# A change to a kernel

A Trainium2 kernel in raw Bass. Each change is traced through the code before it is run; then its result is given, and at the end why.

## The inputs

From the reference program:

~~~python
kernel_name = 'mk_xattn_ffn_d2_seqx_r4_1d689b'
~~~

The reference program's inputs, by name, type and shape:

~~~text
x: float32 [4, 1024, 256]
ctx_1024: float32 [4, 77, 256]
mask_BxSxS2_ff0: float32 [4, 1024, 77]
L0_xattn_Wq: float32 [256, 256]
L0_xattn_bq: float32 [256]
L0_xattn_Wk: float32 [256, 256]
L0_xattn_bk: float32 [256]
L0_xattn_Wv: float32 [256, 256]
L0_xattn_bv: float32 [256]
L0_xattn_Wo: float32 [256, 256]
L0_xattn_bo: float32 [256]
L0_ffn_proj_w: float32 [6, 256]
L0_ffn_anchors: float32 [6, 6]
L0_ffn_routing_temp: float32 []
L0_ffn_w1: float32 [6, 256, 128]
L0_ffn_w2: float32 [6, 128, 256]
L1_xattn_w_q: float32 [256, 256]
L1_xattn_w_kv: float32 [256, 32]
L1_xattn_w_concat: float32 [256, 256]
L1_ffn_w1: float32 [256, 1024]
L1_ffn_b1: float32 [1024]
L1_ffn_w2: float32 [1024, 256]
L1_ffn_b2: float32 [256]
~~~

## The kernel

This version passes the check below. Parts that the changes do not touch are left out, as marked.

~~~python
import concourse.bass as bass
from concourse import mybir
from contextlib import ExitStack
F32 = mybir.dt.float32
F32R = mybir.dt.float32r
I32 = mybir.dt.int32
ALU = mybir.AluOpType
ACT = mybir.ActivationFunctionType
AX = mybir.AxisListType
B, S, D = 4, 1024, 256
T = 77
H, DH = 16, 16
P = 128
# ... lines 14 to 20 stand in the diff
F = 1024
FC = F // P
EPS = 1e-5
TO_256TH = 1.5 * 2.0 ** 15
SEGMENT = 0.25
SEG_BITS = 63
def need(eng, sem, value):
    if isinstance(value, int) and value <= 0:
        return
    eng.wait_ge(sem, value)
class Chain:
    def __init__(self, eng, sem, per_block):
        self.eng, self.sem, self.per, self.n, self.base = eng, sem, per_block, 0, 0
    def block(self, g):
        self.resume(g, 0)
    def resume(self, g, n):
        self.base, self.n = g * self.per, n
    def put(self, ins):
        ins.then_inc(self.sem, 1)
        self.n += 1
    def wait(self):
        self.eng.wait_ge(self.sem, self.base + self.n)
def fill(nc, pool, cleared, fills):
# ... lines 44 to 59 stand in the diff
        self.nc, self.x, self.ident, self.ps_t = nc, x, ident, ps_t
        self.xn = sb(name + "xn", [P, NT, D], F32)
        self.stats = sb(name + "stats", [P, NT, 6], F32)
        self.mv = sb(name + "mv", [P, NT, 2], F32)
# ... lines 64 to 67 left out
        self.xh = sb(name + "xh", [P, slots, C, N], F32R)
        self.xl = sb(name + "xl", [P, slots, C, N], F32R)
# ... lines 70 to 77 left out
    def moments(self, dve, chain, n):
# ... lines 79 to 88 left out
        nc.vector.tensor_scalar(self.var[:], self.mv[:, :, 1:2], EPS, None, ALU.add).then_inc(self.var_ready, 1)
# ... lines 90 to 92 left out
    def invert(self, pool, n):
        pool.wait_ge(self.var_ready, n + 1)
        self.nc.gpsimd.tensor_tensor(self.rstd[:], self.var[:], self.minus_half[:], ALU.pow).then_inc(self.rstd_ready, 1)
    def norm(self, dve, n):
        need(dve, self.turned, C * n)
        dve.wait_ge(self.rstd_ready, n + 1)
        for t in range(NT):
            tile = self.x[:, bass.ds(n * NT + t, 1), :]
            last = self.nc.vector.tensor_scalar(self.xn[:, t:t + 1, :], tile, self.mv[:, t, 0:1], self.rstd[:, t, :],
                                                ALU.subtract, ALU.mult)
        last.then_inc(self.normed, 1)
    def turn(self, pe, n, c):
        for t in range(NT):
            last = self.nc.tensor.transpose(self.ps_t[c][:, t * P:(t + 1) * P],
                                            self.xn[:, t, c * P:(c + 1) * P], self.ident[:, :])
        last.then_inc(self.turned, 1)
    def lead(self, act, n, slot, c):
        act.wait_ge(self.turned, C * n + c + 1)
        self.nc.scalar.activation(self.xh[:, slot % self.slots, c, :], self.ps_t[c][:, :], ACT.Copy).then_inc(self.xh_ready, 1)
    def rest(self, dve, n, slot, c):
        dve.wait_ge(self.xh_ready, C * n + c + 1)
        self.nc.vector.tensor_tensor(self.xl[:, slot % self.slots, c, :], self.ps_t[c][:, :],
                                     self.xh[:, slot % self.slots, c, :].bitcast(F32), ALU.subtract).then_inc(self.xl_ready, 1)
    def project(self, out, wh, wl, cols, slot):
        ops = [(w[:, c, cols], x[:, slot % self.slots, c, :]) for c in range(C) for w, x in
               ((wh, self.xh), (wl, self.xh), (wh, self.xl))]
        for k, (w, x) in enumerate(ops):
            last = self.nc.tensor.matmul(out, w, x, start=(k == 0), stop=(k == len(ops) - 1))
        return last
def attention(nc, x, ident, ps, name, mask, ctx_t, wq, wk, wv, wo, bq, bk, bv, bo, headsel, minus, ident4):
    with ExitStack() as stack:
        def sb(n, shape, dt):
            return stack.enter_context(nc.sbuf_tensor(name + n, shape, dt))
        def sem(n):
            return stack.enter_context(nc.semaphore(name + n))
        W, X, SC, NUM, DEN = ps[0:2], ps[2:4], ps[4:6], ps[6], ps[7]
        cm = Common(nc, sb, sem, "", x, ident, W, 1)
        cols = sb("cols", [P, 2, C], F32)
        wqh, wql = sb("wqh", [P, C, D], F32R), sb("wql", [P, C, D], F32R)
        woh, wol = sb("woh", [P, C, D], F32R), sb("wol", [P, C, D], F32R)
# ... lines 133 to 155 stand in the diff
            ctx = sb1("ctx", [P, C, B * T], F32)
            wraw = [sb1(f"wraw{i}", [P, C, D], F32) for i in range(4)]
            rows = sb1("rows", [1, 2, D], F32)
            hsel = sb1("hsel", [P, HC], F32)
            msel = sb1("msel", [P, 2], F32)
# ... lines 161 to 171 stand in the diff
        kt_ready = sem("kt_ready")
        k_stacked = sem("k_stacked")
        k_stacked_a = sem("k_stacked_a")
        kst_ready = sem("kst_ready")
# ... lines 176 to 178 left out
        ql_ready = sem("ql_ready")
        max_scores = sem("max_scores")
        max_taken = sem("max_taken")
        mt_done = sem("mt_done")
        mt_ready = sem("mt_ready")
        stacked = [sem(f"stacked{c}") for c in range(C)]
        scores = sem("scores")
# ... lines 186 to 191 stand in the diff
        out_done = sem("out_done")
        added = sem("added")
        setup_chain = sem("setup_chain")
# ... lines 195 to 201 stand in the diff
        def _(sp):
            loads = [(ctx[:], ctx_t.rearrange("(c p) n -> p c n", p=P)), (hsel[:], headsel), (msel[:], minus)]
            loads += [(wraw[i][:], w.rearrange("(c p) n -> p c n", p=P)) for i, w in enumerate((wk, wv, wq, wo))]
            if mask is not None:
                sp.wait_ge(cleared, 2)
                loads += [(rows[:, 0, :], bv), (rows[:, 1, :], bo), (cols[:, 0, :], bq), (cols[:, 1, :], bk),
                          (id4f[:], ident4)]
            for dst, src in loads:
# ... lines 210 to 218 stand in the diff
                sp.wait_ge(qh_ready, C * n + c + 1)
                for pair in range(PAIRS):
                    for k in range(2):
                        sp.dma_start(qst[32 * k:32 * k + 32, slot, c * PAIRS + pair, :].bitcast(F32),
                                     qh[32 * pair:32 * pair + 32, c, :].bitcast(F32)).then_inc(stacked[c], 16)
                sp.wait_ge(ql_ready, C * n + c + 1)
                for pair in range(PAIRS):
                    sp.dma_start(qst[64:96, slot, c * PAIRS + pair, :].bitcast(F32),
                                 ql[32 * pair:32 * pair + 32, c, :].bitcast(F32)).then_inc(stacked[c], 16)
            def stack_maxima(n, slot):
                sp.wait_ge(mt_ready, n + 1)
                for c in range(C):
                    for par in range(2):
# ... lines 232 to 280 stand in the diff
            for c in range(1, C):
                for h in range(HC):
                    r = slice(32 * (h // 2), 32 * (h // 2) + 32)
                    for k, part in enumerate((kh, kl, kh)):
                        last = nc.scalar.activation(kall[32 * k:32 * k + 32, c * HC + h, :], part[r, c, :].bitcast(F32),
                                                    ACT.Copy, scale=hsel[r, h:h + 1])
            last.then_inc(k_stacked_a, 1)
            def leading(n, c):
                act.wait_ge(q_done, C * n + c + 1)
                need(act, stacked[c], STACK_INC * n)
                nc.scalar.activation(qh[:, c, :], W[c][:, :], ACT.Identity,
                                     bias=cols[:, 0, c:c + 1]).then_inc(qh_ready, 1)
            def maxima(n):
# ... lines 294 to 317 stand in the diff
            def done():
                chain.wait()
            dve.wait_ge(loaded, 16 * (12 if mask is not None else 7))
            dve.wait_ge(cleared, FILLS)
# ... lines 322 to 325 left out
            if mask is not None:
# ... lines 327 to 347 left out
            for h in range(HC):
                r = slice(32 * (h // 2), 32 * (h // 2) + 32)
                for k, part in enumerate((kh, kl, kh)):
                    nc.vector.tensor_scalar(kall[32 * k:32 * k + 32, h, :], part[r, 0, :].bitcast(F32), hsel[r, h:h + 1], None,
                                            ALU.mult)
            for c in range(C):
                for h in range(HC):
                    nc.vector.tensor_scalar(kblk[:, c, :, h, :], kh[:, c, :].bitcast(F32).rearrange("p (b t) -> p b t", b=B),
                                            hsel[:, h:h + 1], None, ALU.mult)
            for b in range(B):
# ... lines 358 to 369 stand in the diff
                dve.wait_ge(qh_ready, C * n + c + 1)
                need(dve, stacked[c], STACK_INC * n)
                nc.vector.scalar_tensor_tensor(ql[:, c, :], W[c][:, :], cols[:, 0, c:c + 1],
                                               qh[:, c, :].bitcast(F32),
                                               ALU.add, ALU.subtract).then_inc(ql_ready, 1)
            def take_maxima(n, units):
                for u in units:
                    dve.wait_ge(max_scores, 16 * n + u + 1)
                    if u == 0:
                        need(dve, mt_done, n)
                    nc.vector.reduce_max(mx[:, u // 4, 4 * (u % 4):4 * (u % 4) + 4],
# ... lines 381 to 386 stand in the diff
                nc.vector.tensor_tensor(o[:], NUM[:, :], rden[:], ALU.mult).then_inc(o_ready, 1)
                dve.wait_ge(o_ready, C * g + c + 1)
                need(dve, out_done, 2 * g)
                tail.put(nc.vector.tensor_copy(oh[:, c, :], o[:]))
                tail.wait()
                nc.vector.tensor_tensor(ol[:, c, :], o[:], oh[:, c, :].bitcast(F32), ALU.subtract).then_inc(ol_ready, 1)
            def add(g):
                for k in range(2):
                    dve.wait_ge(out_done, 2 * g + k + 1)
                    tiles = x[:, bass.ds(g * NT + 2 * k, 2), :]
# ... lines 397 to 429 stand in the diff
            pe.wait_ge(cleared, FILLS)
            for c in range(C):
                for k in range(C):
                    last = nc.tensor.matmul(W[c][:, 0:B * T], wraw[0][:, k, c * P:(c + 1) * P], ctx[:, k, :],
                                            start=(k == 0), stop=(k == C - 1))
                last.then_inc(kv_done, 1)
            for b in range(B):
                out = (X + SC)[b][0:T, 0:D]
                for k in range(C):
                    nc.tensor.matmul(out, ctx[:, k, b * T:(b + 1) * T], wraw[1][:, k, :], start=(k == 0), stop=False)
                nc.tensor.matmul(out, ones_row[:, :], rows[:, 0, :], start=False, stop=True).then_inc(kv_done, 1)
            pe.wait_ge(split, 1)
# ... lines 442 to 451 stand in the diff
                cm.project(W[c][:, :], wqh, wql, slice(c * P, (c + 1) * P), 0).then_inc(q_done, 1)
# ... lines 453 to 459 stand in the diff
                last = nc.tensor.matmul(bank, qh[:, c, tile], keys, start=True, stop=(mask is None))
                if mask is not None:
                    pe.wait_ge(mask_ready, 2 * n + 1)
                    last = nc.tensor.matmul(bank, mh[:, slot, tile], id4[:, :], start=False, stop=True)
# ... lines 464 to 479 stand in the diff
                                        start=True, stop=(mask is None))
                if mask is not None:
                    pe.wait_ge(mask_ready, 2 * (g + 1))
                    nc.tensor.matmul(out, id4[:, 0:T], mh[:, parity, :], start=False, stop=False)
                    last = nc.tensor.matmul(out, id4[:, 0:T], ml[:, parity, :], start=False, stop=True)
                last.then_inc(scores, 1)
            def weigh(g, batch, group):
                c, par = divmod(group, 2)
                if group == 0:
                    pe.wait_ge(vst_ready, batch + 1)
                if par == 0:
                    need(pe, o_ready, C * g + c)
                pe.wait_ge(probs, H * g + 4 * (group + 1))
                for bank in (NUM, DEN):
                    for k in range(4):
                        w = vst[:, 0, c * PAIRS + k, par, :] if bank is NUM else ones2[:, par, :]
                        last = nc.tensor.matmul(bank[32 * k:32 * k + 32, :], w, pt[:, group % 2, k, :],
                                                start=(par == 0), stop=(par == 1))
# ... lines 498 to 508 stand in the diff
                    for c in range(C):
                        for a, w in ((oh, woh), (oh, wol), (ol, woh)):
# ... lines 511 to 541 stand in the diff
            return stack.enter_context(nc.sbuf_tensor("moe_" + n, shape, dt))
        def sem(n):
            return stack.enter_context(nc.semaphore("moe_" + n))
        W, HID, OUT, RZ, RD = ps[0:2], ps[2:4], ps[4:6], ps[6], ps[7]
        cm = Common(nc, sb, sem, "", x, ident, W, 2)
# ... lines 547 to 564 left out
        cleared = sem("cleared")
# ... lines 566 to 578 left out
        added = sem("added")
        setup_chain = sem("setup_chain")
        r_chain = sem("r_chain")
        block = stack.enter_context(nc.Block())
        @block.sync
        def _(sp):
            for dst, src in ((w1raw[:], w1.rearrange("(c p) n -> p c n", p=P)), (w2raw[:], w2),
                             (projf[:], proj_t.rearrange("(c p) n -> p c n", p=P)), (anchors[:], anchors_t),
                             (tempc[:], temp)):
                sp.dma_start(dst, src).then_inc(loaded, 16)
        @block.gpsimd
        def _(pool):
# ... lines 591 to 593 left out
            def step(g, parity, batch):
                if not is_last(g):
                    cm.invert(pool, g + 1)
                if not is_last(g):
                    power(g + 1)
# ... lines 599 to 604 left out
        def _(act):
# ... lines 606 to 615 left out
            def step(g, parity, batch):
                for e in range(E):
                    gelu(g, e)
                    if e in (2, 3) and not is_last(g):
                        cm.lead(act, g + 1, 1 - parity, e - 2)
                    if e == 4 and not is_last(g):
                        squash(g + 1)
# ... lines 623 to 627 left out
        def _(dve):
            setup = Chain(dve, setup_chain, 0)
            ln = Chain(dve, cm.ln_chain, 2 * NT)
# ... lines 631 to 644 left out
            dve.wait_ge(cleared, 2)
# ... lines 646 to 675 left out
            def rest(g, e):
                dve.wait_ge(hh_ready, E * g + e + 1)
                need(dve, out_done, 2 * (E * g + e - 1))
                nc.vector.tensor_tensor(hl[:, e % 2, :], h[:, e % 2, :], hh[:, e % 2, :].bitcast(F32),
                                        ALU.subtract).then_inc(hl_ready, 1)
            def add(g, slot, e):
                for k in range(2):
                    dve.wait_ge(out_done, 2 * (E * g + e) + k + 1)
                    need(dve, added, 2 * (E * g + e) + k - 1)
                    for t in range(2):
                        tile = x[:, bass.ds(g * NT + 2 * k + t, 1), :]
                        part = OUT[k][:, t * D:(t + 1) * D].rearrange("p (t d) -> p t d", t=1)
                        last = nc.vector.scalar_tensor_tensor(tile, part, weight[:, slot, 2 * k + t, e:e + 1], tile,
                                                              ALU.mult, ALU.add)
                    last.then_inc(added, 1)
            def step(g, parity, batch):
# ... lines 692 to 713 left out
        def _(pe):
            def turn(n, c):
                pe.wait_ge(cm.normed, n + 1)
                need(pe, cm.xl_ready, C * (n - 1) + c + 1)
                cm.turn(pe, n, c)
            def project(n, slot):
                pe.wait_ge(cm.xl_ready, C * (n + 1))
                need(pe, q_ready, n)
                cm.project(RZ[0:E, :], ph, pl, slice(0, E), slot).then_inc(z_done, 1)
            def compare(n):
                pe.wait_ge(q_ready, n + 1)
                need(pe, logit_ready, n)
                for t in range(NT):
                    last = nc.tensor.matmul(RD[:, t * E:(t + 1) * E], q[:, t * P:(t + 1) * P], anchors[:, :],
                                            start=True, stop=True)
                last.then_inc(dot_done, 1)
            def hidden(g, parity, e):
                pe.wait_ge(cm.xl_ready, C * (g + 1))
                need(pe, hh_ready, E * g + e - 1)
                cm.project(HID[e % 2][:, :], w1h, w1l, slice(e * DE, (e + 1) * DE), parity).then_inc(hid_done, 1)
            def output(g, e):
                pe.wait_ge(hl_ready, E * g + e + 1)
                for k in range(2):
                    need(pe, added, 2 * (E * g + e - 1) + k + 1)
                    for t in range(2):
                        tile = slice((2 * k + t) * P, (2 * k + t + 1) * P)
                        for j, (a, w) in enumerate(((hh, w2h), (hh, w2l), (hl, w2h))):
                            last = nc.tensor.matmul(OUT[k][:, t * D:(t + 1) * D], a[:, e % 2, tile], w[:, e, :],
                                                    start=(j == 0), stop=(j == 2))
                    last.then_inc(out_done, 1)
            def step(g, parity, batch):
# ... lines 745 to 761 left out
def mlp(nc, x, ident, ps, w1, b1, w2, b2, out):
    with ExitStack() as stack:
        def sb(n, shape, dt):
            return stack.enter_context(nc.sbuf_tensor("mlp_" + n, shape, dt))
        def sem(n):
            return stack.enter_context(nc.semaphore("mlp_" + n))
        W, HID, OUT = ps[0:2], ps[2:4], ps[4:8]
        cm = Common(nc, sb, sem, "", x, ident, W, 2)
# ... lines 770 to 788 left out
        cleared = sem("cleared")
# ... lines 790 to 802 left out
        added = sem("added")
        stored = sem("stored")
        setup_chain = sem("setup_chain")
        block = stack.enter_context(nc.Block())
# ... lines 807 to 811 left out
        def _(sp):
            for dst, src in ((w1raw[:], w1.rearrange("(c p) n -> p c n", p=P)), (w2raw[:], w2), (b1c[:], b1), (b2f[:], b2)):
                sp.dma_start(dst, src).then_inc(loaded, 16)
            def store(g, parity, batch):
                start = at(sp, g * NT)
                sp.wait_ge(added, 2 * (g + 1))
                sp.dma_start(out[:, bass.ds(start, NT), :], x[:, bass.ds(start, NT), :]).then_inc(stored, 16)
            run_steps(sp, store)
            sp.wait_ge(stored, 16 * BLOCKS)
        @block.gpsimd
        def _(pool):
# ... lines 823 to 827 left out
            def step(g, parity, batch):
                for c in range(FC):
                    k = g * FC + c
                    pool.wait_ge(g_ready, k + 1)
                    need(pool, part_ready, k - 1)
                    nc.gpsimd.tensor_tensor(rise[:, c % 2, :], g1[:, c % R, :], g0[:, c % R, :],
                                            ALU.subtract).then_inc(rise_ready, 1)
                    if c == 1 and not is_last(g):
                        cm.invert(pool, g + 1)
            run_steps(pool, step)
        @block.scalar
        def _(act):
            act.wait_ge(cleared, 2)
# ... lines 841 to 846 left out
            def leading(k, c):
                act.wait_ge(y_ready, k + 1)
                need(act, yl_ready, k - 1)
                nc.scalar.activation(yr[:, c % 2, :], y[:, c % 2, :], ACT.Copy, bias=TO_256TH).then_inc(yr_ready, 1)
                act.wait_ge(yr_ready, k + 1)
                need(act, used, k - R + 1)
                nc.scalar.activation(yh[:, c % R, :], yr[:, c % 2, :], ACT.Identity,
                                     bias=shift[:, 0:1]).then_inc(yh_ready, 1)
            def round_output(g, parity):
                act.wait_ge(used, FC * (g + 1))
                need(act, added, 2 * g)
                for k in range(2):
                    nc.scalar.activation(r[:, k, :, :].rearrange("p t d -> p (t d)"), OUT[2 * parity + k][:, :],
                                         ACT.Copy, bias=TO_256TH).then_inc(r_ready, 1)
            def step(g, parity, batch):
                for c in range(FC):
                    gelus(g * FC + c, c)
                    mid = chunks(g, c, MID)
                    if mid:
                        leading(*mid)
                    if c == USE + 1 and not (isinstance(g, int) and g == 0):
                        round_output(g - 1, 1 - parity)
                    if c in (5, 6) and not is_last(g):
                        cm.lead(act, g + 1, 1 - parity, c - 5)
# ... lines 871 to 877 left out
        def _(dve):
            setup = Chain(dve, setup_chain, 0)
            ln = Chain(dve, cm.ln_chain, 2 * NT)
# ... lines 881 to 883 left out
            dve.wait_ge(cleared, 6)
# ... lines 885 to 896 left out
            def early(k, c):
                dve.wait_ge(hid_done, k + 1)
                nc.vector.tensor_scalar(v[:, c % 2, :], HID[c % 2][:, :], b1c[:, c:c + 1], TO_256TH, ALU.add,
                                        ALU.add).then_inc(v_ready, 1)
# ... lines 901 to 907 left out
            def interpolate(k, c):
# ... lines 909 to 913 left out
                nc.vector.tensor_tensor(y[:, c % 2, :], part[:, c % 2, :], g0[:, c % R, :],
                                        ALU.add).then_inc(y_ready, 1)
            def rest(k, c):
                dve.wait_ge(yh_ready, k + 1)
                need(dve, used, k - R + 1)
                nc.vector.scalar_tensor_tensor(yl[:, c % R, :], yr[:, c % 2, :], TO_256TH,
                                               yh[:, c % R, :].bitcast(F32),
                                               ALU.subtract, ALU.subtract).then_inc(yl_ready, 1)
            def add(g):
                for k in range(2):
                    dve.wait_ge(r_ready, 2 * g + k + 1)
                    tiles = x[:, bass.ds(g * NT + 2 * k, 2), :]
                    nc.vector.scalar_tensor_tensor(tiles, r[:, k, :, :], TO_256TH, tiles, ALU.subtract,
                                                   ALU.add).then_inc(added, 1)
            def step(g, parity, batch):
# ... lines 929 to 951 left out
        def _(pe):
            def turn(n, c):
                pe.wait_ge(cm.normed, n + 1)
                need(pe, cm.xl_ready, C * (n - 1) + c + 1)
                cm.turn(pe, n, c)
            def hidden(k, g, parity, c):
                pe.wait_ge(cm.xl_ready, C * (g + 1))
                need(pe, v_ready, k - 1)
                cm.project(HID[c % 2][:, :], w1h, w1l, slice(c * P, (c + 1) * P), parity).then_inc(hid_done, 1)
            def output(k, g, slot, c):
# ... lines 962 to 967 left out
                for t in range(NT):
                    for a, w in ((yh, w2h), (yh, w2l), (yl, w2h)):
                        last = nc.tensor.matmul(OUT[2 * slot + t // 2][:, t % 2 * D:(t % 2 + 1) * D],
                                                a[:, c % R, t * P:(t + 1) * P], w[:, c, :], start=False,
                                                stop=(c == FC - 1 and t % 2 == 1 and a is yl))
                last.then_inc(used, 1)
            def step(g, parity, batch):
                for c in range(FC):
                    hidden(g * FC + c, g, parity, c)
                    use = chunks(g, c, USE)
                    if use:
                        output(use[0], g if c >= USE else g - 1, parity if c >= USE else 1 - parity, use[1])
                    if c in (4, 5) and not is_last(g):
                        turn(g + 1, c - 4)
# ... lines 982 to 988 left out
def build(nc, x_in, ctx_t, mask_t, a, ident_in, headsel, minus, ident4, out):
    with ExitStack() as stack:
        x = stack.enter_context(nc.sbuf_tensor("x", [P, BLOCKS * NT, D], F32))
        ident = stack.enter_context(nc.sbuf_tensor("ident", [P, P], F32))
        ps = [stack.enter_context(nc.psum_tensor(f"bank{i}", [P, N], F32)) for i in range(8)]
        x_loaded = stack.enter_context(nc.semaphore("x_loaded"))
        with nc.Block() as block:
            @block.sync
            def _(sp):
                sp.dma_start(ident[:], ident_in).then_inc(x_loaded, 16)
                for b in range(B):
                    tiles = slice(b * 2 * NT, (b + 1) * 2 * NT)
                    sp.dma_start(x[:, tiles, :], x_in[:, tiles, :]).then_inc(x_loaded, 16)
                sp.wait_ge(x_loaded, 16 * (B + 1))
# ... lines 1003 to 1008 left out
def kernel(x, ctx_1024, mask_BxSxS2_ff0, L0_xattn_Wq, L0_xattn_bq, L0_xattn_Wk, L0_xattn_bk, L0_xattn_Wv, L0_xattn_bv,
# ... lines 1010 to 1016 left out
    def column(a):
        return arr(np.asarray(a).reshape(-1, P).T)
    w_kv = np.asarray(L1_xattn_w_kv)
    partition = np.arange(P)
    minus = np.zeros((P, 2), np.float32)
    minus[96, 0] = minus[97, 1] = -1.0
    named = {
        "x": arr(np.asarray(x).reshape(BLOCKS * NT, P, D).transpose(1, 0, 2)),
        "ctx": arr(np.asarray(ctx_1024).reshape(B * T, D).T),
        "mask": arr(np.asarray(mask_BxSxS2_ff0).reshape(B * S, T).T),
# ... lines 1027 to 1033 stand in the diff
        "wv0": arr(np.asarray(L0_xattn_Wv).T), "wo0": arr(np.asarray(L0_xattn_Wo).T),
        "bq0": column(L0_xattn_bq), "bk0": column(L0_xattn_bk),
        "bv0": arr(L0_xattn_bv).reshape(1, D), "bo0": arr(L0_xattn_bo).reshape(1, D),
        "proj": arr(np.asarray(L0_ffn_proj_w).T), "anchors": arr(np.asarray(L0_ffn_anchors).T),
        "temp": arr(np.broadcast_to(np.asarray(L0_ffn_routing_temp).reshape(1, 1), (P, 1))),
        "moe_w1": arr(np.asarray(L0_ffn_w1).transpose(1, 0, 2).reshape(D, E * DE)),
        "moe_w2": arr(np.asarray(L0_ffn_w2).transpose(1, 0, 2)),
        "wq1": arr(L1_xattn_w_q), "wk1": arr(np.tile(w_kv[:, :DH], (1, H))), "wv1": arr(np.tile(w_kv[:, DH:], (1, H))),
# ... lines 1042 to 1053 left out
~~~

## The check

Each version is built for the chip and then run in the instruction-level simulator with its race detector on. The run must end, and the outputs must be finite and agree with the reference within bounds. A version can fail by a data race, a semaphore race, a deadlock, NaN or inf, wrong values, a read of memory that it has not written, or a refusal by the build. The simulator fills memory that was never written with NaN and refuses most reads of bytes that still belong to an earlier tile.

## Change 1, to the kernel above

~~~diff
--- before.py
+++ after.py
@@ -14,7 +14,6 @@
 N = 512
 NT = N // P
 BLOCKS = B * S // N
-LOOPS = (BLOCKS - 2) // 2
 C = D // P
 HC = H // C
 E, DE = 6, 128
@@ -44,16 +43,20 @@
     for n, (ap, value) in enumerate(fills):
         nc.gpsimd.memset(ap, value).then_inc(cleared, 1)
         pool.wait_ge(cleared, n + 1)
-def run_steps(eng, step):
+def run_steps(eng, step, ahead=1):
+    trips = (BLOCKS - 1 - ahead) // 2
     step(0, 0, 0)
-    with eng.Fori(0, LOOPS) as it:
+    with eng.Fori(0, trips) as it:
         step(it * 2 + 1, 1, it)
         step(it * 2 + 2, 0, it + 1)
-    step(BLOCKS - 1, 1, B - 1)
+    for g in range(2 * trips + 1, BLOCKS):
+        step(g, g % 2, g // 2)
 def at(eng, place):
     return place if isinstance(place, int) else eng.snap(place)
+def exists(g):
+    return not isinstance(g, int) or 0 <= g < BLOCKS
 def is_last(g):
-    return isinstance(g, int) and g == BLOCKS - 1
+    return not exists(g + 1)
 class Common:
     def __init__(self, nc, sb, sem, name, x, ident, ps_t, slots):
         self.slots = slots
@@ -133,23 +136,23 @@
         kblk = sb("kblk", [P, C, B, HC, T], F32R)
         kall = sb("kall", [P, H, B * T], F32R)
         kst = sb("kst", [P, H, T], F32R)
-        vall = sb("vall", [T, B, H // 2, 2, 32], F32)
-        vst = sb("vst", [T, 1, H // 2, 2, 32], F32)
-        ones2 = sb("ones2", [T, 2, 32], F32)
+        vall = sb("vall", [P, B, H // 2, 2, 32], F32)
+        vst = sb("vst", [P, 1, H // 2, 2, 32], F32)
+        ones2 = sb("ones2", [P, 2, 32], F32)
         bias = sb("bias", [64, 2, D], F32R)
         ones64f, ones64 = sb("ones64f", [64, P], F32), sb("ones64", [64, P], F32R)
         qh, ql = sb("qh", [P, C, N], F32R), sb("ql", [P, C, N], F32R)
         mx = sb("mx", [P, NT, H], F32)
         mt = sb("mt", [H, N], F32R)
-        pt = sb("pt", [T, 2, 4, N], F32)
+        pt = sb("pt", [P, 2, 4, N], F32)
         rden = sb("rden", [P, N], F32)
         o = sb("o", [P, N], F32)
         oh, ol = sb("oh", [P, C, N], F32R), sb("ol", [P, C, N], F32R)
         if mask is not None:
             mraw = sb("mraw", [T, 2, N], F32)
             zero = sb("zero", [T, 1], F32)
-            mh, ml = sb("mh", [T, 2, N], F32R), sb("ml", [T, 2, N], F32R)
-            id4 = sb("id4", [T, 4 * T], F32R)
+            mh, ml = sb("mh", [P, 2, N], F32R), sb("ml", [P, 2, N], F32R)
+            id4 = sb("id4", [P, 4 * T], F32R)
         with ExitStack() as setup:
             def sb1(n, shape, dt):
                 return setup.enter_context(nc.sbuf_tensor(name + n, shape, dt))
@@ -161,11 +164,11 @@
             ones_row = sb1("ones_row", [1, T], F32)
             kt = sb1("kt", [P, C, B * T], F32)
             kh, kl = sb1("kh", [P, C, B * T], F32R), sb1("kl", [P, C, B * T], F32R)
-            id4f = sb1("id4f", [T, 4 * T], F32)
+            id4f = sb1("id4f", [P, 4 * T], F32)
         qst = sb("qst", [P, 2, H // 2, N], F32R)
         loaded = sem("loaded")
         cleared = sem("cleared")
-        mask_in = sem("mask_in")
+        mask_in = [sem(f"mask_in{i}") for i in range(2)]
         mask_ready = sem("mask_ready")
         split = sem("split")
         kv_done = sem("kv_done")
@@ -186,6 +189,7 @@
         probs = sem("probs")
         pv_group = sem("pv_group")
         qst_clear = sem("qst_clear")
+        pt_clear = sem("pt_clear")
         o_ready = sem("o_ready")
         oh_ready = sem("oh_ready")
         ol_ready = sem("ol_ready")
@@ -195,7 +199,7 @@
         b_chain = sem("b_chain")
         PAIRS = HC // 2
         COPIES = 3
-        FILLS = 13 if mask is not None else 12
+        FILLS = 15 if mask is not None else 12
         STACK_INC = 16 * (COPIES * PAIRS + 2)
         block = stack.enter_context(nc.Block())
         @block.sync
@@ -210,9 +214,7 @@
                 sp.dma_start(dst, src).then_inc(loaded, 16)
             def load_mask(n, slot):
                 if mask is not None:
-                    start = at(sp, n * N)
-                    need(sp, mask_ready, 2 * (n - 1))
-                    sp.dma_start(mraw[:, slot, :], mask[:, bass.ds(start, N)]).then_inc(mask_in, 16)
+                    sp.dma_start(mraw[:, slot, :], mask[:, bass.ds(n * N, N)]).then_inc(mask_in[slot], 16)
             def stack_queries(n, slot, c):
                 if c == 0:
                     need(sp, scores, H * (n - 1))
@@ -232,49 +234,55 @@
                         sp.dma_start(qst[96 + par:97 + par, slot, c * PAIRS:(c + 1) * PAIRS, :].bitcast(F32),
                                      mt[c * HC + par:(c + 1) * HC:2, :].bitcast(F32)).then_inc(stacked[c], 16)
             def prepare(n, slot):
-                load_mask(n, slot)
                 for c in range(C):
                     stack_queries(n, slot, c)
                 stack_maxima(n, slot)
             def step(g, parity, batch):
-                if not is_last(g):
+                if exists(g + 1):
                     prepare(g + 1, 1 - parity)
+                if exists(g + 2):
+                    load_mask(g + 2, parity)
+            for n in range(2):
+                load_mask(n, n)
             sp.wait_ge(qst_clear, 1)
             prepare(0, 0)
-            run_steps(sp, step)
+            run_steps(sp, step, ahead=2)
         @block.gpsimd
         def _(pool):
             cm.constants(pool)
             fills = [(cols[:], 0.0), (rows[:], 0.0), (ones_row[:], 1.0), (ones64f[:], 0.0), (kall[:].bitcast(F32), 0.0),
-                     (vall[:], 0.0), (ones2[:], 0.0), (ones2[:, 0, 0:DH], 1.0), (ones2[:, 1, DH:32], 1.0),
+                     (vall[:], 0.0), (ones2[:], 0.0), (ones2[0:T, 0, 0:DH], 1.0), (ones2[0:T, 1, DH:32], 1.0),
                      (bias[:].bitcast(F32), 0.0), (ones64f[0:1, :], 1.0), (ones64f[32:33, :], 1.0)]
-            fill(nc, pool, cleared, fills + ([(zero[:], 0.0)] if mask is not None else []))
+            fill(nc, pool, cleared, fills + ([(zero[:], 0.0), (mh[64:P, :, :].bitcast(F32), 0.0), (ml[64:P, :, :].bitcast(F32), 0.0)]
+                                              if mask is not None else []))
             pool.wait_ge(k_stacked, 1)
             pool.wait_ge(k_stacked_a, 1)
             pool.wait_ge(split, 1)
             nc.gpsimd.memset(qst[:].bitcast(F32), 0.0).then_inc(qst_clear, 1)
             def values(b):
                 nc.gpsimd.tensor_copy(vst[:], vall[:, bass.ds(b, 1), :, :, :]).then_inc(vst_ready, 1)
-            def mask_parts(n, slot):
+            def mask_parts(n, slot, batch):
                 if mask is not None:
-                    pool.wait_ge(mask_in, 16 * (n + 1))
+                    pool.wait_ge(mask_in[slot], 16 * (batch + 1))
                     need(pool, scores, H * (n - 1))
-                    nc.gpsimd.tensor_tensor(mh[:, slot, :], mraw[:, slot, :], zero[:].to_broadcast([T, N]),
+                    nc.gpsimd.tensor_tensor(mh[0:T, slot, :], mraw[:, slot, :], zero[:].to_broadcast([T, N]),
                                             ALU.add).then_inc(mask_ready, 1)
                     pool.wait_ge(mask_ready, 2 * n + 1)
-                    nc.gpsimd.tensor_tensor(ml[:, slot, :], mraw[:, slot, :], mh[:, slot, :].bitcast(F32),
+                    nc.gpsimd.tensor_tensor(ml[0:T, slot, :], mraw[:, slot, :], mh[0:T, slot, :].bitcast(F32),
                                             ALU.subtract).then_inc(mask_ready, 1)
             def step(g, parity, batch):
-                if not is_last(g):
-                    cm.invert(pool, g + 1)
-                    mask_parts(g + 1, 1 - parity)
-                    if parity == 1:
-                        pool.wait_ge(pv_group, 4 * (g + 1))
-                        values(batch + 1)
+                if exists(g + 1):
+                    mask_parts(g + 1, 1 - parity, batch + 1 if parity else batch)
+                if exists(g + 2):
+                    cm.invert(pool, g + 2)
+                if parity == 0 and exists(g - 1):
+                    pool.wait_ge(pv_group, 4 * g)
+                    values(batch)
             values(0)
             cm.invert(pool, 0)
-            mask_parts(0, 0)
-            run_steps(pool, step)
+            mask_parts(0, 0, 0)
+            cm.invert(pool, 1)
+            run_steps(pool, step, ahead=2)
         @block.scalar
         def _(act):
             act.wait_ge(kt_ready, 1)
@@ -294,24 +302,29 @@
                 act.wait_ge(mt_done, n + 1)
                 need(act, stacked[0], STACK_INC * n)
                 need(act, stacked[1], STACK_INC * n)
-                nc.scalar.activation(mt[:], W[0][0:H, :], ACT.Copy).then_inc(mt_ready, 1)
+                nc.scalar.activation(mt[:], X[0][0:H, :], ACT.Copy).then_inc(mt_ready, 1)
             def exp(g, h):
                 act.wait_ge(scores, H * g + h + 1)
                 need(act, pv_group, 4 * g + h // 4 - 1)
-                nc.scalar.activation(pt[:, h // 4 % 2, h % 4, :], SC[h % 2][0:T, :], ACT.Exp).then_inc(probs, 1)
-            def prepare(n, after=None):
-                work = {3: lambda: cm.lead(act, n, 0, 0), 5: lambda: cm.lead(act, n, 0, 1),
-                        8: lambda: leading(n, 0), 9: lambda: leading(n, 1), 15: lambda: maxima(n)}
-                for k, w in work.items():
-                    if after is None or k == after:
-                        w()
+                nc.scalar.activation(pt[0:T, h // 4 % 2, h % 4, :], SC[h % 2][0:T, :], ACT.Exp).then_inc(probs, 1)
             def step(g, parity, batch):
                 for h in range(H):
                     exp(g, h)
-                    if not is_last(g):
-                        prepare(g + 1, h)
-            prepare(0)
-            run_steps(act, step)
+                    if h < C and exists(g + 1):
+                        leading(g + 1, h)
+                    if h in (8, 9) and exists(g + 2):
+                        cm.lead(act, g + 2, 0, h - 8)
+                    if h == 12 and exists(g + 1):
+                        maxima(g + 1)
+            for c in range(C):
+                cm.lead(act, 0, 0, c)
+            for c in range(C):
+                leading(0, c)
+            for c in range(C):
+                cm.lead(act, 1, 0, c)
+            maxima(0)
+            act.wait_ge(pt_clear, 1)
+            run_steps(act, step, ahead=2)
         @block.vector
         def _(dve):
             chain = Chain(dve, setup_chain, 0)
@@ -358,12 +371,13 @@
                 dve.wait_ge(kv_done, C + b + 1)
                 v = (X + SC)[b][0:T, 0:D].rearrange("t (g q d) -> t g q d", q=2, d=DH)
                 for par in range(2):
-                    last = nc.vector.tensor_copy(vall[:, b, :, par, par * DH:(par + 1) * DH], v[:, :, par, :])
+                    last = nc.vector.tensor_copy(vall[0:T, b, :, par, par * DH:(par + 1) * DH], v[:, :, par, :])
             last.then_inc(k_stacked, 1)
             dve.wait_ge(k_stacked, 1)
             dve.wait_ge(k_stacked_a, 1)
-            def keys(b):
-                nc.vector.tensor_copy(kst[:], kall[:, :, bass.ds(b * T, T)].bitcast(F32)).then_inc(kst_ready, 1)
+            def keys(b, c):
+                heads = slice(c * HC, (c + 1) * HC)
+                nc.vector.tensor_copy(kst[:, heads, :], kall[:, heads, bass.ds(b * T, T)].bitcast(F32)).then_inc(kst_ready, 1)
             ln = Chain(dve, cm.ln_chain, 2 * NT)
             tail = Chain(dve, b_chain, 2 * C)
             def rest(n, c):
@@ -381,6 +395,7 @@
                                          X[u % 2][:, 0:4 * T].rearrange("p (h t) -> p h t", h=4),
                                          AX.X).then_inc(max_taken, 1)
             def quotient(g, c):
+                tail.resume(g, C * c)
                 dve.wait_ge(pv_group, 4 * g + 2 * (c + 1))
                 tail.put(nc.vector.reciprocal(rden[:], DEN[:, :]))
                 tail.wait()
@@ -397,33 +412,50 @@
                     nc.vector.tensor_tensor(tiles, tiles, W[k][:, :].rearrange("p (t d) -> p t d", t=2),
                                             ALU.add).then_inc(added, 1)
             def step(g, parity, batch):
-                tail.block(g)
-                n = g + 1
-                if not is_last(g):
-                    cm.moments(dve, ln, n)
-                    cm.norm(dve, n)
-                    cm.rest(dve, n, 0, 0)
-                    cm.rest(dve, n, 0, 1)
+                n, m = g + 1, g + 2
+                if exists(m):
+                    cm.moments(dve, ln, m)
+                if exists(g - 1):
+                    quotient(g - 1, 1)
+                if exists(n):
                     rest(n, 0)
                     rest(n, 1)
-                    take_maxima(n, range(8))
+                if exists(m):
+                    cm.norm(dve, m)
+                if exists(n):
+                    take_maxima(n, range(0, 6))
+                if exists(g - 1):
+                    add(g - 1)
+                if exists(n):
+                    take_maxima(n, range(6, 14))
+                if exists(m):
+                    cm.rest(dve, m, 0, 0)
+                if exists(n):
+                    take_maxima(n, range(14, 16))
+                if exists(m):
+                    cm.rest(dve, m, 0, 1)
                 quotient(g, 0)
-                if not is_last(g):
-                    take_maxima(n, range(8, 16))
-                quotient(g, 1)
-                if parity == 1 and not is_last(g):
-                    dve.wait_ge(scores, H * (g + 1))
-                    keys(batch + 1)
-                add(g)
-            keys(0)
+                if parity == 1 and exists(n):
+                    for c in range(C):
+                        dve.wait_ge(scores, H * g + HC * (c + 1))
+                        keys(batch + 1, c)
+            nc.vector.memset(pt[64:P, :, :, :], 0.0).then_inc(pt_clear, 1)
+            for c in range(C):
+                keys(0, c)
             cm.moments(dve, ln, 0)
             cm.norm(dve, 0)
             for c in range(C):
                 cm.rest(dve, 0, 0, c)
             for c in range(C):
                 rest(0, c)
+            cm.moments(dve, ln, 1)
+            cm.norm(dve, 1)
+            for c in range(C):
+                cm.rest(dve, 1, 0, c)
             take_maxima(0, range(16))
-            run_steps(dve, step)
+            run_steps(dve, step, ahead=2)
+            quotient(BLOCKS - 1, 1)
+            add(BLOCKS - 1)
         @block.tensor
         def _(pe):
             pe.wait_ge(loaded, 16 * (12 if mask is not None else 7))
@@ -442,10 +474,8 @@
             pe.wait_ge(k_stacked, 1)
             def turn(n, c):
                 pe.wait_ge(cm.normed, n + 1)
-                if c == 0:
-                    need(pe, mt_ready, n)
-                need(pe, ql_ready, C * n)
-                need(pe, added, 2 * (n - 2) + c + 1)
+                need(pe, ql_ready, C * (n - 1) + c + 1)
+                need(pe, added, 2 * (n - 3) + c + 1)
                 cm.turn(pe, n, c)
             def queries(n, c):
                 pe.wait_ge(cm.xl_ready, C * n + C)
@@ -453,7 +483,10 @@
             def max_unit(n, slot, batch, u):
                 t, c, half = u // 4, u % 4 // 2, u % 2
                 pe.wait_ge(qh_ready, C * n + c + 1)
-                need(pe, max_taken, 16 * n + u - 1)
+                if u == 0:
+                    need(pe, mt_ready, n)
+                else:
+                    need(pe, max_taken, 16 * n + u - 1)
                 bank = X[u % 2][:, 0:4 * T]
                 tile = slice(t * P, (t + 1) * P)
                 keys = kblk[:, c, bass.ds(batch, 1), 4 * half:4 * half + 4, :]
@@ -464,16 +497,15 @@
                 last.then_inc(max_scores, 1)
             def turn_maxima(n):
                 pe.wait_ge(max_taken, 16 * (n + 1))
-                pe.wait_ge(ql_ready, C * n + 1)
                 for t in range(NT):
-                    last = nc.tensor.transpose(W[0][0:H, t * P:(t + 1) * P], mx[:, t, :], ident[:, :])
+                    last = nc.tensor.transpose(X[0][0:H, t * P:(t + 1) * P], mx[:, t, :], ident[:, :])
                 last.then_inc(mt_done, 1)
             def score(g, parity, batch, i):
                 c, par, k = i // HC, i // 4 % 2, i % 4
                 if i % HC == 0:
                     pe.wait_ge(stacked[c], STACK_INC * (g + 1))
-                if i == 0:
-                    pe.wait_ge(kst_ready, batch + 1)
+                if i % HC == 0:
+                    pe.wait_ge(kst_ready, C * batch + c + 1)
                 need(pe, probs, H * g + i - 1)
                 out = SC[i % 2][0:T, :]
                 last = nc.tensor.matmul(out, kst[:, c * HC + 2 * k + par, :], qst[:, parity, c * PAIRS + k, :],
@@ -498,11 +530,10 @@
                 last.then_inc(pv_group, 1)
             def output(g, k):
                 pe.wait_ge(ol_ready, C * (g + 1))
-                n = g if is_last(g) else g + 1
-                if k == 0:
-                    pe.wait_ge(mt_ready, n + 1)
-                pe.wait_ge(ql_ready, C * (n + 1))
-                need(pe, added, 2 * (g - 1) + k + 1)
+                if exists(g + 2):
+                    pe.wait_ge(ql_ready, C * (g + 2) + k + 1)
+                else:
+                    pe.wait_ge(added, 2 * (g - 1) + k + 1)
                 nc.tensor.matmul(W[k][:, :], ones64[:, :], bias[:].rearrange("r k d -> r (k d)"), start=True, stop=False)
                 for t in range(2):
                     tile = slice((2 * k + t) * P, (2 * k + t + 1) * P)
@@ -511,31 +542,39 @@
                             last = nc.tensor.matmul(W[k][:, t * D:(t + 1) * D], a[:, c, tile], w[:, c, :], start=False,
                                                     stop=(t == 1 and c == C - 1 and a is ol))
                 last.then_inc(out_done, 1)
-            def prepare(n, slot, batch):
-                yield 1, lambda: turn(n, 0)
-                yield 3, lambda: turn(n, 1)
-                yield 6, lambda: queries(n, 0)
-                yield 7, lambda: queries(n, 1)
-                for u in range(16):
-                    yield 8 + u // 2, lambda u=u: max_unit(n, slot, batch, u)
-            def step(g, parity, batch):
-                beside = [] if is_last(g) else list(prepare(g + 1, 1 - parity, batch + 1 if parity else batch))
+            def step(g, parity, batch):
+                slot = 1 - parity
+                next_batch = batch + 1 if parity else batch
                 for i in range(H):
                     score(g, parity, batch, i)
-                    for place, work in beside:
-                        if place == i:
-                            work()
+                    if i < C and exists(g + 1):
+                        queries(g + 1, i)
+                    if i == 1 and exists(g - 1):
+                        weigh(g - 1, batch if parity else batch - 1, 3)
+                    if i in (3, 4, 5, 6, 7, 8, 9, 10) and exists(g + 1):
+                        for u in (2 * (i - 3), 2 * (i - 3) + 1):
+                            max_unit(g + 1, slot, next_batch, u)
+                    if i in (5, 6) and exists(g - 1):
+                        output(g - 1, i - 5)
+                    if i in (9, 10) and exists(g + 2):
+                        turn(g + 2, i - 9)
+                    if i == 12 and exists(g + 1):
+                        turn_maxima(g + 1)
                     if i % 4 == 1 and i > 4:
                         weigh(g, batch, i // 4 - 1)
-                weigh(g, batch, 3)
-                if not is_last(g):
-                    turn_maxima(g + 1)
-                for k in range(2):
-                    output(g, k)
-            for _, work in prepare(0, 0, 0):
-                work()
+            for c in range(C):
+                turn(0, c)
+            for c in range(C):
+                queries(0, c)
+            for c in range(C):
+                turn(1, c)
+            for u in range(16):
+                max_unit(0, 0, 0, u)
             turn_maxima(0)
-            run_steps(pe, step)
+            run_steps(pe, step, ahead=2)
+            weigh(BLOCKS - 1, B - 1, 3)
+            for k in range(2):
+                output(BLOCKS - 1, k)
 def experts(nc, x, ident, ps, proj_t, anchors_t, temp, w1, w2):
     with ExitStack() as stack:
         def sb(n, shape, dt):
@@ -1027,7 +1066,7 @@
         "ident": np.eye(P, dtype=np.float32),
         "headsel": (partition[:, None] // DH == np.arange(HC)[None, :]).astype(np.float32),
         "minus": minus,
-        "ident4": np.tile(np.eye(T, dtype=np.float32), (1, 4)),
+        "ident4": np.tile(np.eye(P, T, dtype=np.float32), (1, 4)),
     }
     weights = {
         "wq0": arr(np.asarray(L0_xattn_Wq).T), "wk0": arr(np.asarray(L0_xattn_Wk).T),
~~~

### Trace

1. Hunks, in order.
 - `LOOPS` removed.
 - `run_steps` gains `ahead`; `exists` is new and `is_last` is redefined.
 - `vall`, `vst`, `ones2`, `pt`, `mh`, `ml`, `id4`, `id4f` grow from T to P partitions.
 - `mask_in` becomes two semaphores; `pt_clear` is new; FILLS 13→15.
 - SP: mask loads run two blocks ahead, without the `mask_ready` wait and without `at`.
 - Pool: two more fills, `mask_parts` takes a batch, `invert` runs two ahead, `values` moves.
 - ACT: `maxima` reads X[0]; the step order changes.
 - DVE: `keys` is halved (two `kst_ready` per batch), `quotient` resumes `tail`, the step is reordered, `pt[64:P]` is cleared.
 - PE: waits change in `turn`, `max_unit`, `turn_maxima`, `score`, `output`; the schedule is new.
 - Host: `ident4` becomes [128, 308].

2. Trips. BLOCKS = 8. With `ahead=1`, trips = 3: g = 0, 1..6, 7 as before. With `ahead=2`, trips = 2: g = 0, 1..4, then 5, 6, 7. Symbolic g makes `exists` true; the largest g+2 is 6 and the smallest g-1 is 0, both real. Parity and batch are g%2 and g//2 in both forms. `is_last` still means g = 7. No printed line outside the diff names `LOOPS`.

3. Padded rows: who writes partitions 77..127?
 - `vall` and `ones2` are filled whole, and `vst` copies one batch of `vall` on all partitions.
 - `pt[64:P]` is cleared by DVE before `pt_clear`. ACT does `act.wait_ge(pt_clear, 1)` before the first `exp`, and PE reads behind `probs`.
 - `mh[64:P]` and `ml[64:P]` are filled on Pool, each fill waited; rows 64..76 are rewritten by `mask_parts` later on Pool.
 - `id4f` arrives by DMA with 128 rows. The copy into `id4` is left out; its destination grows with its source.
 PE waits `cleared` ≥ FILLS = 12+1+2 = 15, matching the list; without a mask it is 12. A `[T,…]` tensor already reserved its bytes on all partitions, so no space grows. K = 128 is legal for the array, and a memset at partition 64 over 64 rows is a plain write. The extra products are 0·0.

4. Mask loads. Can `load_mask(g+2, parity)` overwrite `mraw` still read by `mask_parts(g)`? Before it, SP runs `prepare(g+1)`, ending with `sp.wait_ge(mt_ready, n + 1)` = g+2. That follows `turn_maxima(g+1)`, hence `max_unit(g+1)`, which waited `mask_ready` ≥ 2(g+1)+1 = 2g+3. Both increments of block g lie below that count, so the reads are over. Two DMAs on one `mask_in[slot]` are never in flight together for the same reason. Counts: n=2 is slot 0, wait 32, second load; n=7 (g=6, parity 0, batch 3) waits 64 on slot 1, fourth load. The offset `n * N` is an expression of the loop variable rather than a bare register rewritten by the kernel; the highest dynamic end is 6·512+512 = 3584 of 4096.

5. `mh` reuse: `need(pool, scores, H * (n - 1))` covers block n-2's scores; its max units were issued earlier on PE, and the Trainium skill's TensorE page says matmuls complete in program order. Closed.

6. W banks on PE in step g: `queries(g+1,0/1)` at i=0,1; `output(g-1,k)` at 5,6; `turn(g+2,c)` at 9,10.
 - `queries(n)` waits `xl_ready` C·n+C: both readers of the turned data are done, ACT's through `xh_ready`.
 - `output(g-1,k)` waits `ql_ready` C(g+1)+k+1, so ACT and DVE have read W[k].
 - `turn(g+2,c)` waits `added` 2(g-1)+c+1, so `add(g-1)` has read W[c].
 - At the end, `output(6)` waits `added` 11 and 12, from `add(5)`; `output(7)` waits 13 and 14, from `add(6)`.
 - In the prologue `turn(1,c)` waits `ql_ready` c+1. For `turn(2)` the added term is ≤ 0 and skipped; no output preceded it.

7. X[0] now holds transposed maxima. `turn_maxima` waits `max_taken` 16(n+1), so the bank is free. The next block's unit 0 waits `mt_ready` n, so ACT has read it. Unit 1 uses X[1], whose unit 15 was already taken; unit 2 waits 16n+1. The `W[0]` waits that left are no longer needed. `mx` is still guarded by `mt_done`.

8. Single `xh`/`xl` slot and `xn`. `lead(g+2,c)` waits `turned`, incremented by PE after `queries(g+1,·)`, so the old `xh` has been read; `xl` follows `xh_ready`. `norm(m)` waits `turned` C·m, both turns of m-1. `moments(m)` rewrites `var` after `norm(m-1)` waited for its `rstd_ready`, and `invert(m)` waits `var_ready`, incremented after `norm(m-1)` on strict FIFO DVE.

9. `qh`: `leading(g+1)` waits `q_done`, behind all `max_unit(g)` on PE, and `stacked[c]` STACK_INC·(g+1). That also implies block g's `ql_ready`, so DVE's read is over. 16·14 = 224 per block: 12 copies plus 2 maxima rows per c. Closed.

10. Halved keys: `kst_ready` reaches 2 from batch 0. At g=1 DVE waits `scores` 16+8 = 24 before heads 0..7 and 32 before 8..15. At g=2 PE waits 3 then 4. g=5 loads batch 3; PE's g=6 waits 7 and 8. Each half's old readers are exactly the counted scores.

11. `tail.resume(g, C*c)`: two puts per quotient, per block 4. c=0 starts at 4g, c=1 at 4g+2, and DVE issues (g-1,1) before (g,0), so no count is skipped. `oh[:,0]` of g is written after `out_done` 2g.

12. NUM, DEN, `pt`, `vst`. Group 3 of g-1 runs at step g, i=1; group 0 at i=5 waits `o_ready` 2g, meaning `quotient(g-1,1)` has read the banks; group 2 at 13 waits 2g+1. `exp(g,4)` needs `pv_group` 4g, available from i=1. `values(1)` at g=2 waits `pv_group` 8, after block 1's last read, and `weigh(2,1,0)` waits `vst_ready` 2.

13. Is there a cycle in the middle step? DVE takes units 0..5, then `add(g-1)` needs outputs at i=5 and 6. Unit 7 at i=6 needs six taken: satisfied, so output 1 is reached. Units 6..13 follow; unit 15 at i=10 needs 14 taken: satisfied before `cm.rest(m,0,0)`. ACT at h=8 waits the turn at i=9, whose `score(9)` needs only exp 0..7; h=9 waits i=10, whose score needs exp 0..8. Units 14 and 15 are taken, `turn_maxima` at i=12 goes, and ACT's h=12 follows. `weigh(g,2)` at 13 needs `quotient(g,0)`, which needs group 1 from i=9. DVE's final score waits need nothing later from DVE. No cycle.

14. Prologue and tail. PE turn 0, queries 0, turn 1, units of 0; ACT lead 0, leading 0, lead 1, maxima 0; DVE matches. Pool reaches `mask_parts(0)` before `invert(1)`, and SP issues both masks before waiting `qst_clear`. Step 7: DVE does `quotient(6,1)`, `add(6)`, `quotient(7,0)`; PE then does group 3 of block 7 and its outputs, which the closing `quotient(7,1)` and `add(7)` meet.

15. Nothing found fails. The riskiest new access is the unguarded-looking mask load into `mraw`, closed by `sp.wait_ge(mt_ready, n + 1)` through `mask_ready` 2n+1. What stays open is the left-out `moments` and setup lines, and how the builder lowers the unsnapped DMA offset. The forecast is that this version passes.

Verdict before the run: it passes the check (chance of passing: 88 in 100).

### Result

The version passed the check.

## Why change 1 passed

A near version failed with a semaphore race:

~~~text
SemaphoreRace: Pool (I-382) waits for semaphore $111 l0_mask_in >= 16, which can be met by SP (I-86) (incremented it to 16) and also by SP (I-87) (incremented it to 32): on hardware the wait may pass after either.
~~~

From that version to this one:

~~~diff
--- before.py
+++ after.py
@@ -169,5 +169,5 @@
         loaded = sem("loaded")
         cleared = sem("cleared")
-        mask_in = sem("mask_in")
+        mask_in = [sem(f"mask_in{i}") for i in range(2)]
         mask_ready = sem("mask_ready")
         split = sem("split")
@@ -215,7 +215,5 @@
             def load_mask(n, slot):
                 if mask is not None:
-                    start = at(sp, n * N)
-                    need(sp, mask_ready, 2 * (n - 1))
-                    sp.dma_start(mraw[:, slot, :], mask[:, bass.ds(start, N)]).then_inc(mask_in, 16)
+                    sp.dma_start(mraw[:, slot, :], mask[:, bass.ds(n * N, N)]).then_inc(mask_in[slot], 16)
             def stack_queries(n, slot, c):
                 if c == 0:
@@ -241,8 +239,8 @@
                 stack_maxima(n, slot)
             def step(g, parity, batch):
+                if exists(g + 1):
+                    prepare(g + 1, 1 - parity)
                 if exists(g + 2):
                     load_mask(g + 2, parity)
-                if exists(g + 1):
-                    prepare(g + 1, 1 - parity)
             for n in range(2):
                 load_mask(n, n)
@@ -264,7 +262,7 @@
             def values(b):
                 nc.gpsimd.tensor_copy(vst[:], vall[:, bass.ds(b, 1), :, :, :]).then_inc(vst_ready, 1)
-            def mask_parts(n, slot):
+            def mask_parts(n, slot, batch):
                 if mask is not None:
-                    pool.wait_ge(mask_in, 16 * (n + 1))
+                    pool.wait_ge(mask_in[slot], 16 * (batch + 1))
                     need(pool, scores, H * (n - 1))
                     nc.gpsimd.tensor_tensor(mh[0:T, slot, :], mraw[:, slot, :], zero[:].to_broadcast([T, N]),
@@ -275,5 +273,5 @@
             def step(g, parity, batch):
                 if exists(g + 1):
-                    mask_parts(g + 1, 1 - parity)
+                    mask_parts(g + 1, 1 - parity, batch + 1 if parity else batch)
                 if exists(g + 2):
                     cm.invert(pool, g + 2)
@@ -283,5 +281,5 @@
             values(0)
             cm.invert(pool, 0)
-            mask_parts(0, 0)
+            mask_parts(0, 0, 0)
             cm.invert(pool, 1)
             run_steps(pool, step, ahead=2)
~~~

The place that could most easily break is the mask prefetch. Blocks 0 and 1 are loaded back to back, and later loads reuse a slot with no `mask_ready` wait of their own.

The near version put both prologue loads on one `mask_in`. Its message names that pair: Pool's wait for 16 "can be met by" I-86 and also by I-87. The Trainium skill's DMA page states the rule. Engines finish independently, so two transfers in flight on one semaphore can fill a count before the first has landed. On a chip that could mean stale mask bytes (not run).

Here `.then_inc(mask_in[slot], 16)` separates the two, and `pool.wait_ge(mask_in[slot], 16 * (batch + 1))` counts loads of one slot.

Reuse of a slot is ordered by placing `prepare(g + 1, 1 - parity)` before `load_mask(g + 2, parity)`. The former ends behind `sp.wait_ge(mt_ready, n + 1)`, that is g+2. `max_unit(g+1)` had to wait for `mask_ready` 2g+3, above block g's 2g+1 and 2g+2. So Pool has waited for block g's load and finished reading `mraw` before the next load of that slot is issued.

The trace in hindsight. The forecast was right. Step 4 decided it: it covers both the overwrite of `mraw` and the count on each `mask_in[slot]`, with block 2 waiting for 32 and block 7 for 64, as the code gives. Step 3 rested on a left-out copy into `id4`, and step 8 partly on left-out lines of `moments`. The pass settles, for the checker, the offset `n * N` without `at`, the padded rows and the cycle question of step 13. Step 4 explains the slot reuse; the near version's message shows only the two prologue loads.

To carry over. When a change prefetches DMA loads into alternating slots, check that no two loads in flight share a semaphore on which a wait counts only one of them. Check too that each reload of a slot is issued behind a wait proving that the slot's previous load was awaited and read.
